# A change to a kernel

A Trainium2 kernel in raw Bass. Each change is traced through the code before it is run; then its result is given, and at the end why.

## The inputs

From the reference program:

~~~python
kernel_name = 'mk_gnn_ffn_d1_gnn_r32_7d39a7'
_drawn_inputs = setup_inputs
def setup_inputs(seed: int=0):
    np.random.seed(seed)
    _w = jnp.asarray
    def _rec_inputs():
        import jax
        import jax.numpy as jnp
        _gk = jax.random.key(seed)
        x = -0.0002117 + 1 * jax.random.normal(jax.random.fold_in(_gk, 1), (3125, 256), jnp.float32)
        src = jax.random.randint(jax.random.fold_in(_gk, 2), (50000,), 0, 3125, jnp.int32)
        dst = jax.random.randint(jax.random.fold_in(_gk, 3), (50000,), 0, 3125, jnp.int32)
        _o = jnp.argsort(dst, stable=True)
        src = src[_o]
        dst = dst[_o]
        return (x, src, dst)
    x, src, dst = _rec_inputs()
    def _L0_gnn_setup():
        import jax, jax.numpy as jnp
        import numpy as np
        N_NODES = 3125
        N_EDGES = 100000
        D = 256
        key = jax.random.key(seed)
        ks = jax.random.split(key, 6)
        x = jax.random.normal(ks[0], (N_NODES, D), dtype=jnp.float32)
        edge_src = jax.random.randint(ks[1], (N_EDGES,), 0, N_NODES, dtype=jnp.int32)
        edge_dst = jax.random.randint(ks[2], (N_EDGES,), 0, N_NODES, dtype=jnp.int32)
        w = jnp.ones((1,), dtype=jnp.float32) * 3.0
        W1 = jax.random.normal(ks[3], (64, D), dtype=jnp.float32) * 0.05
        W2 = jax.random.normal(ks[4], (32, 64), dtype=jnp.float32) * 0.1
        W3 = jax.random.normal(ks[5], (D, 32), dtype=jnp.float32) * 0.1
        return {'x': x, 'edge_src': edge_src, 'edge_dst': edge_dst, 'w': w, 'W1': W1, 'W2': W2, 'W3': W3}
    _L0_gnn_all = _L0_gnn_setup()
    _L0_gnn_in = {k: v for k, v in _L0_gnn_all.items() if k in ('w', 'W1', 'W2', 'W3')}
    del _L0_gnn_all
    def _L0_ffn_setup():
        import jax, jax.numpy as jnp
        import numpy as np
        TOP_K = 2
        key = jax.random.key(seed)
        ks = jax.random.split(key, 4)
        B, L, D, H, E = (8, 128, 256, 1024, 8)
        s = 0.02
        return {'x': jax.random.normal(ks[0], (B, L, D), jnp.float32), 'Wg': jax.random.normal(ks[1], (D, E), jnp.float32) * s, 'bg': jnp.zeros((E,), jnp.float32), 'W1': jax.random.normal(ks[2], (E, D, H), jnp.float32) * s, 'b1': jnp.zeros((E, H), jnp.float32), 'W2': jax.random.normal(ks[3], (E, H, D), jnp.float32) * s, 'b2': jnp.zeros((E, D), jnp.float32)}
    _L0_ffn_all = _L0_ffn_setup()
    _L0_ffn_in = {k: v for k, v in _L0_ffn_all.items() if k in ('Wg', 'bg', 'W1', 'b1', 'W2', 'b2')}
    del _L0_ffn_all
    return {'x': x, 'src': src, 'dst': dst, 'L0_gnn_w': _L0_gnn_in['w'], 'L0_gnn_W1': _L0_gnn_in['W1'], 'L0_gnn_W2': _L0_gnn_in['W2'], 'L0_gnn_W3': _L0_gnn_in['W3'], 'L0_ffn_Wg': _L0_ffn_in['Wg'], 'L0_ffn_bg': _L0_ffn_in['bg'], 'L0_ffn_W1': _L0_ffn_in['W1'], 'L0_ffn_b1': _L0_ffn_in['b1'], 'L0_ffn_W2': _L0_ffn_in['W2'], 'L0_ffn_b2': _L0_ffn_in['b2']}
def setup_inputs(seed=0):
    import zlib
    import numpy as np
    out = dict(_drawn_inputs(seed))
    spreads = {'L0_ffn_bg': (0.0, 0.328), 'L0_ffn_b1': (0.0, 0.633), 'L0_ffn_b2': (0.0, 0.1)}
    factors = {}
    for name, (base, spread) in spreads.items():
        noise = np.random.default_rng([zlib.crc32(name.encode()), seed]).standard_normal(out[name].shape)
        drawn = base * np.exp(spread * noise) if base else spread * noise
        out[name] = jnp.asarray(drawn.astype(out[name].dtype))
    for name, factor in factors.items():
        out[name] = (out[name] * factor).astype(out[name].dtype)
    return out
~~~

## The kernel

This version passes the check below. Parts that the changes do not touch are left out, as marked.

~~~python
from contextlib import ExitStack
import concourse.bass as bass
from concourse import mybir
P = 128
NODES, D, EDGES = 3125, 256, 50000
F1, F2 = 64, 32
EXPERTS, HID, TOPK = 8, 1024, 2
TILES = -(-NODES // P)
ROWS = TILES * P
TAIL = NODES - (TILES - 1) * P
GROUP = 5
GROUPS = TILES // GROUP
UNROLL = 8
EDGE_TILES = -(-EDGES // (P * UNROLL)) * UNROLL
EDGE_LOOPS = EDGE_TILES // UNROLL
HOT_RING = 4
BANK = 512
SLOT_TILES = (TOPK * NODES + EXPERTS * (P - 1)) // P
CHUNK = 1024
CHUNKS = 2 * EXPERTS * D * HID // (P * CHUNK)
HALF = CHUNK // 2
CENTER = NODES // 2
EPS = 1e-5
Z_SCALE, X_SCALE, W_SCALE, H_SCALE = 2.0**5, 2.0**11, 2.0**8, 2.0**4
PADDED_POSITION = 65536.0
def gnn_moe(nc, x, src, dst, w, w1gT, w2gT, w3gT, wg, bg, weights, b1, b2, out):
    fp32, fp16, i32 = mybir.dt.float32, mybir.dt.float16, mybir.dt.int32
    ALU, ACT, AX = mybir.AluOpType, mybir.ActivationFunctionType, mybir.AxisListType
    z_table = nc.dram_tensor("z_table", (ROWS, P), fp16).ap()
    x_table = nc.dram_tensor("x_table", (ROWS + P, 2 * D), fp16).ap()
    total = nc.dram_tensor("total", (ROWS + P, D), fp32).ap()
    ctx = ExitStack()
    with ctx:
        def sb(name, shape, dt=fp32):
            return ctx.enter_context(nc.sbuf_tensor(name, shape, dt))
        def sem(name):
            return ctx.enter_context(nc.semaphore(name))
        w_hi = sb("w_hi", [P, CHUNKS * 1024], fp16)
        w_lo = sb("w_lo", [P, CHUNKS * 1024], fp16)
        shared = sb("shared", [P, EXPERTS * HID])
        hot = shared[:, 0:HOT_RING * 1564].bitcast(fp16).rearrange("p (r n) -> p r n", r=HOT_RING)
        node_iota = shared[:, HOT_RING * 1564:HOT_RING * 1564 + 1564].bitcast(fp16)[:, 0:NODES]
        agg_sb = shared[:, 0:ROWS]
        b1_rep = shared[:, :]
        xs = sb("xs", [P, TILES, D])
        z32 = sb("z32", [P, TILES, F1])
        stage = sb("stage", [P, 2, HALF])
        z_rows = sb("z_rows", [P, UNROLL, P], fp16)
        src_i = sb("src_i", [P, EDGE_TILES], i32)
        dst_i = sb("dst_i", [P, EDGE_TILES], i32)
        src_f = src_i[:, :].bitcast(fp32)
        dst_slot = sb("dst_slot", [P, UNROLL], i32)
        spare = w_lo[:, (CHUNKS - 16) * 1024:].bitcast(fp32)
        xn = spare[:, 0:GROUP * D].rearrange("p (j d) -> p j d", j=GROUP)
        xnT = [spare[:, n * GROUP * D:(n + 1) * GROUP * D].rearrange("p (j d) -> p j d", j=GROUP) for n in (1, 2)]
        z_tab = spare[:, 3 * GROUP * D:3 * GROUP * D + TILES * F1].bitcast(fp16).rearrange(
            "p (i c) -> p i c", i=TILES)
        hid1T = shared[:, ROWS:ROWS + GROUP * P]
        x_tab = shared[:, 0:TILES * D].bitcast(fp16).rearrange("p (i c) -> p i c", i=TILES)
        xn2T = [a.rearrange("p (j d) -> p j d", j=GROUP)
                for a in (shared[:, TILES * D:(TILES + GROUP) * D],
                          z32[:, :, :].rearrange("p i f -> p (i f)")[:, 0:GROUP * D])]
        hid2T = stage[:, :, :].rearrange("p s n -> p (s n)")[:, 0:GROUP * P // 2].bitcast(fp16)
        h3_sb = [shared[:, ROWS + GROUP * P + n * GROUP * D:ROWS + GROUP * P + (n + 1) * GROUP * D] for n in range(2)]
        z_now = stage[:, :, :].rearrange("p s n -> p (s n)")[:, GROUP * P:GROUP * P + GROUP * F1].rearrange(
            "p (j f) -> p j f", j=GROUP)
        w1g = sb("w1g", [P, 2, F1])
        w2g = sb("w2g", [F1, P])
        w3g = sb("w3g", [3 * F2, D])
        w3_parts = sb("w3_parts", [3 * F2, D], fp16)
        wgate = sb("wgate", [P, 2, EXPERTS])
        bg_rep = sb("bg_rep", [P, EXPERTS])
        w_rep = sb("w_rep", [P, 1])
        ident = sb("ident", [P, P])
        ident16 = sb("ident16", [P, P], fp16)
        w_ident = sb("w_ident", [P, P])
        fold = sb("fold", [P, F1])
        zero16 = sb("zero16", [P, P], fp16)
        eps_t = sb("eps_t", [P, 1])
        unread = sb("unread", [P, 1])
        bn = sb("bn", [P, TILES, 6])
        mv = sb("mv", [P, TILES, 2])
        std = sb("std", [P, TILES])
        rstd = sb("rstd", [P, TILES])
        nmr = sb("nmr", [P, TILES])
        rstd1 = sb("rstd1", [P, TILES])
        xs_flat = xs[:, :, :].rearrange("p i d -> p (i d)")
        TE = TILES * EXPERTS
        used = [0]
        def part(n):
            a = used[0]
            used[0] += n
            return xs_flat[:, a:a + n]
        def te(ap):
            return ap.rearrange("p (i e) -> p i e", e=EXPERTS)
        logits, eq, cand, first1, first2, logits2, both, tmp = (part(TE) for _ in range(8))
        total_em, scan_em, pos_all, tmp2 = (part(TE) for _ in range(4))
        ones_te = part(TE)
        v1, i1, v2, i2, dlt, ex, s1 = (part(TILES) for _ in range(7))
        gate2 = part(TOPK * TILES)
        pos2 = part(TOPK * TILES)
        pos_i = part(TOPK * TILES).bitcast(i32)
        hi_i = part(TOPK * TILES).bitcast(i32)
        lo_i = part(TOPK * TILES).bitcast(i32)
        hi_f, lo_f = part(TOPK * TILES), part(TOPK * TILES)
        tot_e, n_tiles, c_tiles, off_e, off2_e = (part(EXPERTS) for _ in range(5))
        n_int, n_int2 = part(EXPERTS).bitcast(i32), part(EXPERTS).bitcast(i32)
        tile_ge = stage[:, 1, 0:SLOT_TILES * EXPERTS]
        tile_e = part(SLOT_TILES)
        z_flat = z32[:, :, :].rearrange("p i f -> p (i f)")
        SLOT_COLS = 5
        lo_hot, hot_hi, val_hi = (part(2 * SLOT_COLS * n) for n in (P, SLOT_TILES, 2 * SLOT_TILES))
        lo_hot = lo_hot.rearrange("p (s c n) -> p s c n", s=2, c=SLOT_COLS)
        hot_hi = hot_hi.rearrange("p (s c n) -> p s c n", s=2, c=SLOT_COLS)
        val_hi = val_hi.rearrange("p (s c v n) -> p s c v n", s=2, c=SLOT_COLS, v=2)
        slot_row1, is_pad, pad_f = (z_flat[:, 1024 + n * SLOT_TILES:1024 + (n + 1) * SLOT_TILES] for n in range(3))
        e_iota = sb("e_iota", [P, EXPERTS])
        valid = sb("valid", [P, TILES])
        pad_pos = sb("pad_pos", [P, TILES])
        rows_flat = z_rows[:, :, :].rearrange("p j c -> p (j c)").bitcast(fp32)
        lo_iota = rows_flat[:, 0:P]
        hi_iota = sb("hi_iota", [P, SLOT_TILES])
        row_iota = sb("row_iota", [P, TOPK * TILES])
        trash_iota = sb("trash_iota", [P, 1])
        before = rows_flat[:, P:2 * P]
        ones = rows_flat[:, 2 * P:3 * P]
        slot_row = sb("slot_row", [P, SLOT_TILES], i32)
        slot_gate = sb("slot_gate", [P, SLOT_TILES])
        tile_expert = sb("tile_expert", [P, SLOT_TILES], i32)
        tile_base = sb("tile_base", [P, SLOT_TILES], i32)
        tok_slot = sb("tok_slot", [P, 1], i32)
        dest_slot = sb("dest_slot", [P, 1], i32)
        b2_rep = xs_flat[:, TILES * D - EXPERTS * D:]
        hb = xs_flat[:, TILES * D - EXPERTS * D - HID:TILES * D - EXPERTS * D]
        assert used[0] <= TILES * D, used
        hid32 = stage[:, :, :].rearrange("p s n -> p (s n)")
        y_a = rows_flat[:, 0:D]
        y_b = rows_flat[:, D:2 * D]
        x_rows = z_flat[:, 0:D].bitcast(fp16)
        xT = z_flat[:, D:2 * D].bitcast(fp16)
        hT_hi = xs_flat[:, 0:HID // 2].bitcast(fp16)
        hT_lo = xs_flat[:, HID // 2:HID].bitcast(fp16)
        ps = ctx.enter_context(nc.psum_tensor("ps", [P, 8 * BANK], fp32))
        ps_t = [ps[:, j * BANK:j * BANK + D] for j in range(GROUP)]
        ps_z = [ps[:, b * BANK:b * BANK + GROUP * F1] for b in (5, 6)]
        ps_agg = ps[:, 0:NODES]
        ps_idle = ps[:, 3 * BANK:4 * BANK]
        ps_u = ps[0:F1, 0:GROUP * P]
        ps_h2 = ps[:, 2 * BANK:2 * BANK + GROUP * P]
        ps_h3 = ps[:, 4 * BANK:4 * BANK + GROUP * D]
        ps_gate = ps[:, 7 * BANK:7 * BANK + TE]
        ps_count = ps[:, 0:2 * TE]
        ps_slot = ps[:, BANK:BANK + 2 * SLOT_TILES]
        ps_hid = ps[:, 0:HID]
        ps_hT = ps[:, 2 * BANK:2 * BANK + HID]
        ps_xT = ps[:, 4 * BANK:4 * BANK + D].bitcast(fp16)
        ps_y = ps[:, 5 * BANK:5 * BANK + D]
        S = {n: sem(n) for n in (
            "table_loaded w3_hi_ok w3_ok h2_hi h3_sb_ok z_now_ok const2 rstd1_ok zero_rows params_in edges_in consts zeros const_chain stats aggr std_ok rstd_ok nmr_ok xn_ok "
            "xs_ok xnT_ps xnT_sb z_ps z32_ok z_hi z_lo z_stored src_ok wident_ok idx_copied "
            "hot_ok edge_done w_hi_ok w_lo_ok agg_copied u_ps h1_ok h2_ps h2_ok h3_ps x1_ok "
            "stats2 aggr2 std2_ok rstd2_ok nmr2_ok xn2_ok xn2T_ps xn2T_sb gates_ps x_hi x_lo "
            "x_stored chain exp_in exp_ok counts_in counts_ps lo_hot_ok values_ok hot_hi_ok pair_done slots_ps "
            "tables_ok biases_in biases2_in tok_gathered tok_ps tok_sb hid_ps hb_ok gelu_ok hT_ps hT_hi_ok "
            "hT_lo_ok y_ps y_a_ok y_ok y_scattered tok_idx dest_idx out_stored"
        ).split()}
        held = {e.engine: sem(f"held{n}") for n, e in enumerate((nc.gpsimd, nc.vector))}
        z_in = [sem(f"z_in{j}") for j in range(UNROLL)]
        w_in = [sem(f"w_in{s}") for s in range(2)]
        x_in = [sem(f"x_in{g}") for g in range(GROUPS)]
        x1_stored = [sem(f"x1_stored{g}") for g in range(GROUPS)]
        table_z = z_table.rearrange("(i p) c -> p i c", p=P)
        table_x = x_table.rearrange("(i p) c -> p i c", p=P)
        table_x1 = total.rearrange("(i p) c -> p i c", p=P)
        wflat = weights.rearrange("(q p) n -> q p n", p=P)
        full = TILES - 1
        BATCHES_1 = (slice(0, 3 * GROUP), slice(3 * GROUP, TILES))
        BATCHES_2 = (slice(0, 3 * GROUP), slice(3 * GROUP, TILES))
        PARAMS = 10
        def zeros_wide(n):
            return zero16[:, 0:1].broadcast_to([P, n])
        def bcast(ap, n):
            return ap.rearrange("p (o k) -> p o k", o=1).broadcast_to([P, n, ap.shape[1]])
        def bcast_in(ap, n):
            return ap.rearrange("p (k o) -> p k o", o=1).broadcast_to([P, ap.shape[1], n])
        def peeled(eng, n):
            yield 0
            with eng.Fori(1, n) as i:
                yield i
        def freed(eng, name, n):
            if not (isinstance(n, int) and n <= 0):
                eng.wait_ge(S[name], n)
        def hold(eng):
            eng.sem_inc(held[eng.engine], 1)
        block = ctx.enter_context(nc.Block())
        @block.sync
        def _(sp):
            for g in range(GROUPS):
                tiles = slice(g * GROUP, min((g + 1) * GROUP, full))
                sp.dma_start(xs[:, tiles, :], x[tiles.start * P:tiles.stop * P, :].rearrange(
                    "(i p) d -> p i d", p=P)).then_inc(x_in[g], 16)
            sp.wait_ge(S["zeros"], 1)
            sp.dma_start(xs[0:TAIL, full, :], x[full * P:NODES, :]).then_inc(x_in[GROUPS - 1], 16)
            sp.dma_start(w1g[:, :, :], w1gT.rearrange("(c p) f -> p c f", p=P)).then_inc(S["params_in"], 16)
            for n in range(3):
                sp.dma_start(w2g[:, n * F2:(n + 1) * F2], w2gT).then_inc(S["params_in"], 16)
                sp.dma_start(w3g[n * F2:(n + 1) * F2, :], w3gT).then_inc(S["params_in"], 16)
            sp.dma_start(wgate[:, :, :], wg.rearrange("(c p) e -> p c e", p=P)).then_inc(S["params_in"], 16)
            sp.dma_start(bg_rep[:, :], bg.rearrange("(o e) -> o e", o=1).broadcast_to([P, EXPERTS])).then_inc(S["params_in"], 16)
            sp.dma_start(w_rep[:, :], w.rearrange("(o e) -> o e", o=1).broadcast_to([P, 1])).then_inc(S["params_in"], 16)
            sp.dma_start(src_i[:, :], src).then_inc(S["edges_in"], 16)
            sp.dma_start(dst_i[:, :], dst).then_inc(S["edges_in"], 16)
            with sp.Fori(0, GROUPS) as g:
                sp.wait_ge(S["z_lo"], g + 1)
                sp.dma_start(table_z[:, bass.ds(g * GROUP, GROUP), :],
                             z_tab[:, bass.ds(g * GROUP, GROUP), :]).then_inc(S["z_stored"], 16)
            for s in range(2):
                sp.dma_start(stage[:, s, :], wflat[0, :, s * HALF:(s + 1) * HALF]).then_inc(w_in[s], 16)
            with sp.Fori(1, CHUNKS) as i:
                for s in range(2):
                    sp.wait_ge(S["w_lo_ok"], 2 * i + (s - 1))
                    sp.dma_start(stage[:, s, :], wflat[bass.ds(i, 1), :, s * HALF:(s + 1) * HALF].rearrange(
                        "q p n -> p (q n)")).then_inc(w_in[s], 16)
            sp.wait_ge(S["zeros"], 4)
            zeros32 = zero16[:, :].bitcast(fp32)
            for table, n in ((x_table.bitcast(fp32), D), (total, D)):
                sp.dma_start(table[ROWS:, :].rearrange("p (a b) -> p a b", b=P // 2),
                             zeros32.rearrange("p (o b) -> p o b", o=1).broadcast_to([P, n * 2 // P, P // 2])
                             ).then_inc(S["zero_rows"], 16)
            for g in range(GROUPS):
                group = slice(g * GROUP, (g + 1) * GROUP)
                sp.wait_ge(S["x1_ok"], g + 1)
                sp.dma_start(table_x1[:, group, :], xs[:, group, :]).then_inc(x1_stored[g], 16)
            with sp.Fori(0, GROUPS) as g:
                sp.wait_ge(S["x_lo"], g + 1)
                sp.dma_start(table_x[:, bass.ds(g * GROUP, GROUP), :],
                             x_tab[:, bass.ds(g * GROUP, GROUP), :]).then_inc(S["x_stored"], 16)
            sp.wait_ge(S["gates_ps"], GROUPS)
            sp.wait_ge(S["x_stored"], 16 * GROUPS)
            sp.dma_start(b1_rep, b1.rearrange("(o n) -> o n", o=1).broadcast_to([P, EXPERTS * HID])).then_inc(S["biases_in"], 16)
            sp.wait_ge(S["slots_ps"], 1)
            sp.dma_start(b2_rep, b2.rearrange("(o n) -> o n", o=1).broadcast_to([P, EXPERTS * D])).then_inc(S["biases2_in"], 16)
            sp.wait_ge(S["y_scattered"], 16 * SLOT_TILES)
            sp.dma_start(out.rearrange("n d -> (n d)").rearrange("(k m) -> k m", k=P),
                         total[0:NODES, :].rearrange("n d -> (n d)").rearrange("(k m) -> k m", k=P)
                         ).then_inc(S["out_stored"], 16)
            sp.wait_ge(S["out_stored"], 16)
        @block.gpsimd
        def _(pool):
            pool.memset(ident[:, :], 0.0).then_inc(S["const_chain"], 1)
            pool.memset(ident16[:, :], 0.0).then_inc(S["const_chain"], 1)
            pool.memset(fold[:, :], 0.0).then_inc(S["const_chain"], 1)
            pool.memset(valid[:, :], 1.0).then_inc(S["const_chain"], 1)
            pool.memset(pad_pos[:, :], 0.0).then_inc(S["const_chain"], 1)
            pool.wait_ge(S["const_chain"], 5)
            def select(ap, op, fill, base, pattern, mult):
                pool.affine_select(out=ap, in_=ap, compare_op=op, fill=fill, base=base,
                                   pattern=pattern, channel_multiplier=mult).then_inc(S["const_chain"], 1)
            select(ident[:, :], ALU.not_equal, 1.0, 0, [[-1, P]], 1)
            select(ident16[:, :], ALU.not_equal, 1.0, 0, [[-1, P]], 1)
            select(fold[:, :], ALU.not_equal, 1.0, 0, [[-1, F1]], 1)
            select(valid[:, full:TILES], ALU.is_gt, 0.0, TAIL, [[0, 1]], -1)
            select(pad_pos[:, full:TILES], ALU.is_gt, PADDED_POSITION, TAIL, [[0, 1]], -1)
            pool.wait_ge(S["const_chain"], 10)
            select(fold[:, :], ALU.not_equal, 1.0, -F1, [[-1, F1]], 1)
            imprecise = dict(allow_small_or_imprecise_dtypes=True)
            for ap, pattern, base, mult in (
                (node_iota, [[1, NODES]], -CENTER, 0),
                (e_iota[:, :], [[1, EXPERTS]], -EXPERTS, 0),
                (hi_iota[:, :], [[1, SLOT_TILES]], 0, 0),
                (row_iota[:, :], [[0, TOPK], [P, TILES]], 1, 1),
                (trash_iota[:, :], [[0, 1]], ROWS + 1, 1),
            ):
                pool.iota(ap, pattern=pattern, base=base, channel_multiplier=mult, **imprecise).then_inc(S["const_chain"], 1)
            pool.wait_ge(S["const_chain"], 16)
            pool.memset(dest_slot[:, :], 0).then_inc(S["consts"], 1)
            pool.wait_ge(S["edges_in"], 32)
            pool.wait_ge(S["z_stored"], 16 * GROUPS)
            with pool.Fori(0, EDGE_LOOPS) as i:
                for j in range(UNROLL):
                    pool.wait_ge(S["idx_copied"], UNROLL * i + (j + 1))
                    hold(pool)
                    pool.indirect_dma_start(
                        out=z_rows[:, j, :], out_offset=None, in_=z_table,
                        in_offset=bass.IndirectOffsetOnAxis(ap=dst_slot[:, j:j + 1], axis=0)).then_inc(z_in[j], 16)
            pool.wait_ge(S["w_lo_ok"], 2 * CHUNKS)
            for g in peeled(pool, GROUPS):
                freed(pool, "u_ps", g)
                pool.tensor_copy(z_now[:, :, :], z32[:, bass.ds(g * GROUP, GROUP), :]).then_inc(S["z_now_ok"], 1)
            pool.wait_ge(S["edge_done"], EDGE_TILES + UNROLL + 1)
            pool.memset(ones, 1.0).then_inc(S["const2"], 1)
            pool.memset(before, 1.0).then_inc(S["const2"], 1)
            pool.iota(lo_iota, pattern=[[1, P]], base=0, channel_multiplier=0, **imprecise).then_inc(S["const2"], 1)
            pool.wait_ge(S["const2"], 2)
            pool.affine_select(out=before, in_=before, compare_op=ALU.is_gt, fill=0.0, base=0,
                               pattern=[[1, P]], channel_multiplier=-1).then_inc(S["const2"], 1)
            pool.sem_inc(S["values_ok"], 4)
            with pool.Fori(0, TOPK * TILES // (2 * SLOT_COLS)) as i:
                for s in range(2):
                    cols = bass.ds(i * (2 * SLOT_COLS) + s * SLOT_COLS, SLOT_COLS)
                    pool.wait_ge(S["pair_done"], 2 * i + (s + 1))
                    pool.wait_ge(S["hot_hi_ok"], 2 * i + (s + 1))
                    for v, values in enumerate((row_iota, gate2)):
                        pool.tensor_tensor(val_hi[:, s, :, v, :], hot_hi[:, s], bcast_in(values[:, cols], SLOT_TILES),
                                           ALU.mult).then_inc(S["values_ok"], 1)
            pool.wait_ge(S["tables_ok"], 1)
            pool.wait_ge(S["x_stored"], 16 * GROUPS)
            pool.wait_ge(S["zero_rows"], 32)
            def gather(t):
                pool.tensor_copy(tok_slot[:, :], slot_row[:, bass.ds(t, 1)]).then_inc(S["tok_idx"], 1)
                pool.wait_ge(S["tok_idx"], t + 1)
                hold(pool)
                pool.indirect_dma_start(
                    out=x_rows, out_offset=None, in_=x_table,
                    in_offset=bass.IndirectOffsetOnAxis(ap=tok_slot[:, 0:1], axis=0)).then_inc(S["tok_gathered"], 16)
            def scatter(t):
                freed(pool, "y_scattered", 16 * t)
                pool.tensor_copy(dest_slot[:, :], slot_row[:, bass.ds(t, 1)]).then_inc(S["dest_idx"], 1)
                pool.wait_ge(S["dest_idx"], t + 1)
                pool.wait_ge(S["y_ok"], t + 1)
                hold(pool)
                pool.indirect_dma_start(
                    out=total, out_offset=bass.IndirectOffsetOnAxis(ap=dest_slot[:, 0:1], axis=0),
                    in_=y_b, in_offset=None, compute_op=ALU.add).then_inc(S["y_scattered"], 16)
# ... lines 325 to 335 left out
        def _(dve):
# ... lines 337 to 340 left out
            def stats(g, names):
                n_stats, n_aggr = names
                for i in range(g * GROUP, (g + 1) * GROUP):
                    dve.bn_stats(bn[:, i, :], xs[:, i, :]).then_inc(S[n_stats], 1)
                dve.wait_ge(S[n_stats], (g + 1) * GROUP)
                for i in range(g * GROUP, (g + 1) * GROUP):
                    dve.bn_aggr(mv[:, i, :], bn[:, i, :]).then_inc(S[n_aggr], 1)
            def scales(batches, b, n_std, n_rstd, n_nmr):
                part = batches[b]
                dve.wait_ge(S[n_std], b + 1)
                dve.reciprocal(rstd[:, part], std[:, part]).then_inc(S[n_rstd], 1)
                dve.wait_ge(S[n_rstd], b + 1)
                dve.scalar_tensor_tensor(nmr[:, part], mv[:, part, 0], -1.0, rstd[:, part],
                                         ALU.mult, ALU.mult).then_inc(S[n_nmr], 1)
                dve.wait_ge(S[n_nmr], b + 1)
            def normalize(g):
                for j in range(GROUP):
                    i = bass.ds(g * GROUP + j, 1)
                    freed(dve, "xnT_ps", GROUP * g + (j + 1 - GROUP))
                    dve.tensor_scalar(xn[:, j, :], xs[:, i, :].rearrange("p i d -> p (i d)"),
                                      rstd[:, i], nmr[:, i], ALU.mult, ALU.add).then_inc(S["xn_ok"], 1)
            def x_stats(g):
                dve.wait_ge(x_in[g], 32 if g == GROUPS - 1 else 16)
                stats(g, ("stats", "aggr"))
            def z_halves(g):
                group = slice(g * GROUP, (g + 1) * GROUP)
                dve.wait_ge(S["z_ps"], g + 1)
                pz = ps_z[g % 2].rearrange("p (j f) -> p j f", f=F1)
                dve.tensor_scalar(z32[:, group, :], pz, Z_SCALE, None, ALU.mult).then_inc(S["z32_ok"], 1)
                dve.tensor_scalar(z_tab[:, group, 0:F1], pz, Z_SCALE, None, ALU.mult).then_inc(S["z_hi"], 1)
                dve.wait_ge(S["z32_ok"], g + 1)
                dve.wait_ge(S["z_hi"], g + 1)
                dve.tensor_tensor(z_tab[:, group, F1:P], z32[:, group, :], z_tab[:, group, 0:F1],
                                  ALU.subtract).then_inc(S["z_lo"], 1)
# ... lines 375 to 402 left out
            def one_hots(i):
                for j in range(UNROLL):
                    dve.wait_ge(S["edge_done"], UNROLL * i + (j + 1 + UNROLL - HOT_RING))
                    dve.tensor_scalar(hot[:, j % HOT_RING, 0:NODES], node_iota,
                                      src_f[:, bass.ds(i * UNROLL + j, 1)], None,
                                      ALU.is_equal).then_inc(S["hot_ok"], 1)
# ... lines 409 to 415 left out
            with dve.Fori(CHUNKS, EDGE_LOOPS) as i:
                one_hots(i)
            half = 3 * BANK
            dve.wait_ge(S["edge_done"], EDGE_TILES + UNROLL + 1)
            dve.memset(agg_sb[:, NODES:ROWS], 0.0).then_inc(S["agg_copied"], 1)
            dve.tensor_copy(agg_sb[:, half:NODES], ps_agg[:, half:NODES]).then_inc(S["agg_copied"], 1)
            def low_h2(g):
                low = slice(F2, 2 * F2)
                dve.wait_ge(S["h2_hi"], g + 1)
                dve.scalar_tensor_tensor(hid2T[low, :], ps_h2[low, :], 0.0, hid2T[low, :],
                                         ALU.max, ALU.subtract).then_inc(S["h2_ok"], 1)
            def x1_rows(g):
                rows = xs[:, g * GROUP:(g + 1) * GROUP, :].rearrange("p j d -> p (j d)")
                dve.wait_ge(S["h3_sb_ok"], g + 1)
                dve.tensor_tensor(rows, h3_sb[g % 2], rows, ALU.add).then_inc(S["x1_ok"], 1)
                dve.wait_ge(S["x1_ok"], g + 1)
                stats(g, ("stats2", "aggr2"))
            def x_low(g):
                group = slice(g * GROUP, (g + 1) * GROUP)
                dve.wait_ge(S["x_hi"], g + 1)
                dve.scalar_tensor_tensor(x_tab[:, group, D:2 * D], xs[:, group, :], X_SCALE, x_tab[:, group, 0:D],
                                         ALU.mult, ALU.subtract).then_inc(S["x_lo"], 1)
            def normalize_x1(g):
                dve.wait_ge(x1_stored[g], 16)
                for i in range(g * GROUP, (g + 1) * GROUP):
                    dve.tensor_scalar(xs[:, i, :], xs[:, i, :], rstd[:, i:i + 1], nmr[:, i:i + 1],
                                      ALU.mult, ALU.add).then_inc(S["xn2_ok"], 1)
# ... lines 443 to 457 left out
            def step(ins):
                chain[0] += 1
                ins.then_inc(S["chain"], 1)
                dve.wait_ge(S["chain"], chain[0])
# ... lines 462 to 466 left out
            def first_of(values, v, idx, mask):
                step(dve.tensor_reduce(v, te(values), AX.X, ALU.max))
                step(dve.tensor_tensor(te(eq), te(values), bcast_in(v, EXPERTS), ALU.is_equal))
                step(dve.scalar_tensor_tensor(te(cand), te(eq), -float(EXPERTS), e_b, ALU.mult, ALU.add))
                step(dve.tensor_reduce(idx, te(cand), AX.X, ALU.min))
                step(dve.tensor_scalar(idx, idx, float(EXPERTS), None, ALU.add))
                step(dve.tensor_tensor(te(mask), e_b, bcast_in(idx, EXPERTS), ALU.is_equal))
# ... lines 474 to 528 left out
            def copy_xT(t):
                dve.wait_ge(S["tok_ps"], t + 1)
                dve.tensor_copy(xT, ps_xT).then_inc(S["tok_sb"], 1)
            def add_b1(t):
                ex_t = dve.value_load(tile_expert[0:1, bass.ds(t, 1)], min_val=0, max_val=EXPERTS - 1)
                dve.wait_ge(S["hid_ps"], t + 1)
                dve.scalar_tensor_tensor(hb, ps_hid, 1.0 / (X_SCALE * W_SCALE), b1_rep[:, bass.ds(ex_t * HID, HID)],
                                         ALU.mult, ALU.add).then_inc(S["hb_ok"], 1)
            def low_half(t):
                dve.wait_ge(S["hT_hi_ok"], t + 1)
                dve.scalar_tensor_tensor(hT_lo, ps_hT, H_SCALE, hT_hi, ALU.mult, ALU.subtract).then_inc(S["hT_lo_ok"], 1)
            def add_b2(t):
                ex_t = dve.value_load(tile_expert[0:1, bass.ds(t, 1)], min_val=0, max_val=EXPERTS - 1)
                dve.wait_ge(S["y_ps"], t + 1)
                freed(dve, "y_ok", t)
                dve.scalar_tensor_tensor(y_a, ps_y, 1.0 / (H_SCALE * W_SCALE), b2_rep[:, bass.ds(ex_t * D, D)],
                                         ALU.mult, ALU.add).then_inc(S["y_a_ok"], 1)
# ... lines 546 to 562 left out
        def _(act):
            act.wait_ge(S["zeros"], 4)
            def load_table(function):
                act.activation(unread[:, :], eps_t[:, :], function).then_inc(S["table_loaded"], 1)
            def deviations(part, n_aggr, n_std):
                act.wait_ge(S[n_aggr], part.stop)
                act.activation(std[:, part], mv[:, part, 1], ACT.Sqrt, bias=eps_t[:, 0:1]).then_inc(S[n_std], 1)
            load_table(ACT.Sqrt)
            deviations(BATCHES_1[0], "aggr", "std_ok")
            def copy_transposed(g, target, names, buffers=1):
                n_ps, n_sb, n_free = names
                freed(act, n_free, g + 1 - buffers)
                for j in range(GROUP):
                    act.wait_ge(S[n_ps], GROUP * g + (j + 1))
                    act.activation(target[:, j, :], ps_t[j], ACT.Copy).then_inc(S[n_sb], 1)
            for g in range(GROUPS):
                copy_transposed(g, xnT[g % 2], ("xnT_ps", "xnT_sb", "z_ps"), 2)
                if g == 2:
                    deviations(BATCHES_1[1], "aggr", "std_ok")
            act.wait_ge(S["z_stored"], 16 * GROUPS)
            def indices(i):
                for j in range(UNROLL):
                    act.wait_ge(S["edge_done"], UNROLL * i + (j + 1))
                    act.activation(dst_slot[:, j:j + 1], dst_i[:, bass.ds(i * UNROLL + j, 1)],
                                   ACT.Copy).then_inc(S["idx_copied"], 1)
            act.wait_ge(S["edges_in"], 32)
            act.wait_ge(S["rstd1_ok"], 1)
            with act.Fori(0, CHUNKS) as i:
                indices(i)
                for s in range(2):
                    act.wait_ge(w_in[s], 16 * i + 16)
                    act.activation(w_hi[:, bass.ds(i * CHUNK + s * HALF, HALF)], stage[:, s, :], ACT.Copy,
                                   scale=W_SCALE).then_inc(S["w_hi_ok"], 1)
            with act.Fori(CHUNKS, CHUNKS + GROUPS) as i:
                indices(i)
                for j in range(GROUP):
                    at = bass.ds((i - CHUNKS) * GROUP + j, 1)
                    row = xs[:, at, :].rearrange("p i d -> p (i d)")
                    act.activation(row, row, ACT.Identity, bias=nmr[:, at], scale=rstd1[:, at]).then_inc(S["xs_ok"], 1)
            with act.Fori(CHUNKS + GROUPS, EDGE_LOOPS) as i:
                indices(i)
            half = 3 * BANK
            act.wait_ge(S["edge_done"], EDGE_TILES + UNROLL + 1)
            act.activation(agg_sb[:, 0:half], ps_agg[:, 0:half], ACT.Copy).then_inc(S["agg_copied"], 1)
            act.wait_ge(S["w_lo_ok"], 2 * CHUNKS)
            def h3_rows(g):
                act.wait_ge(S["h3_ps"], g + 1)
                freed(act, "x1_ok", g - 1)
                act.activation(h3_sb[g % 2], ps_h3, ACT.Relu, scale=1.0 / (H_SCALE * W_SCALE)).then_inc(S["h3_sb_ok"], 1)
            for g in range(GROUPS):
                act.wait_ge(S["u_ps"], g + 1)
                freed(act, "h2_ps", g)
                act.activation(hid1T[0:F1, :], ps_u, ACT.Relu, scale=H_SCALE / Z_SCALE).then_inc(S["h1_ok"], 1)
                act.wait_ge(S["h2_ps"], g + 1)
                freed(act, "h3_ps", g)
                act.activation(hid2T[0:3 * F2, :], ps_h2[0:3 * F2, :], ACT.Relu).then_inc(S["h2_hi"], 1)
                if g > 0:
                    h3_rows(g - 1)
            deviations(BATCHES_2[0], "aggr2", "std2_ok")
            h3_rows(GROUPS - 1)
            for g in range(GROUPS):
                group = slice(g * GROUP, (g + 1) * GROUP)
                copy_transposed(g, xn2T[g % 2], ("xn2T_ps", "xn2T_sb", "gates_ps"), 2)
                if g == 1:
                    deviations(BATCHES_2[1], "aggr2", "std2_ok")
                act.activation(x_tab[:, group, 0:D], xs[:, group, :], ACT.Copy, scale=X_SCALE).then_inc(S["x_hi"], 1)
            act.wait_ge(S["exp_in"], 1)
            act.activation(ex, dlt, ACT.Exp).then_inc(S["exp_ok"], 1)
            act.wait_ge(S["table_loaded"], 1)
            load_table(ACT.Gelu)
            def gelu(t):
                act.wait_ge(S["hb_ok"], t + 1)
                freed(act, "hT_ps", t)
                act.activation(hid32, hb, ACT.Gelu).then_inc(S["gelu_ok"], 1)
            def high_half(t):
                act.wait_ge(S["hT_ps"], t + 1)
                act.activation(hT_hi, ps_hT, ACT.Copy, scale=H_SCALE).then_inc(S["hT_hi_ok"], 1)
            def weigh(t):
                act.wait_ge(S["y_a_ok"], t + 1)
                freed(act, "y_scattered", 16 * t)
                act.activation(y_b, y_a, ACT.Copy, scale=slot_gate[:, bass.ds(t, 1)]).then_inc(S["y_ok"], 1)
            act.wait_ge(S["x_stored"], 16 * GROUPS)
            gelu(0)
            for t in peeled(act, SLOT_TILES - 1):
                high_half(t)
                gelu(t + 1)
                weigh(t)
            high_half(SLOT_TILES - 1)
            weigh(SLOT_TILES - 1)
        @block.tensor
        def _(pe):
            def keep_busy(n):
                with pe.Fori(0, n) as _i:
                    pe.matmul(ps_idle, zero16[:, 0:P], zeros_wide(BANK), start=True, stop=True)
            pe.wait_ge(S["zeros"], 4)
            keep_busy(26)
            pe.wait_ge(S["consts"], 1)
            def transposes(g, rows, names, banks=range(GROUP)):
                n_rows, n_ps, n_sb = names
                for j in banks:
                    pe.wait_ge(S[n_rows], GROUP * g + (j + 1))
                    freed(pe, n_sb, GROUP * g + (j + 1 - GROUP))
                    for c in range(2):
                        last = pe.transpose(ps_t[j][:, c * P:(c + 1) * P], rows[:, j, c * P:(c + 1) * P], ident[:, :])
                    last.then_inc(S[n_ps], 1)
            def z_product(g):
                freed(pe, "z_lo", g - 1)
                for j in range(GROUP):
                    pe.wait_ge(S["xnT_sb"], GROUP * g + (j + 1))
                    for c in range(2):
                        last = pe.matmul(ps_z[g % 2][:, j * F1:(j + 1) * F1], xnT[g % 2][:, j, c * P:(c + 1) * P],
                                         w1g[:, c, :], start=c == 0, stop=c == 1)
                last.then_inc(S["z_ps"], 1)
            transposes(0, xn, ("xn_ok", "xnT_ps", "xnT_sb"))
            pe.wait_ge(S["params_in"], 16 * PARAMS)
            for g in range(GROUPS - 1):
                transposes(g + 1, xn, ("xn_ok", "xnT_ps", "xnT_sb"))
                z_product(g)
            z_product(GROUPS - 1)
            banks = [(a, min(a + BANK, NODES)) for a in range(0, NODES, BANK)]
            pe.wait_ge(S["zeros"], 4)
            pe.wait_ge(S["z_lo"], GROUPS)
            for a, b in banks:
                last = pe.matmul(ps_agg[:, a:b], zero16[:, 0:P], zeros_wide(b - a), start=True, stop=False,
                                 skip_group_check=True)
            last.then_inc(S["edge_done"], UNROLL)
            with pe.Fori(0, EDGE_LOOPS) as i:
                for j in range(UNROLL):
                    pe.wait_ge(z_in[j], 16 * i + 16)
                    pe.wait_ge(S["hot_ok"], UNROLL * i + (j + 1))
                    for a, b in banks:
                        last = pe.matmul(ps_agg[:, a:b], z_rows[:, j, :], hot[:, j % HOT_RING, a:b],
                                         start=False, stop=False, skip_group_check=True)
                    last.then_inc(S["edge_done"], 1)
            for a, b in banks:
                last = pe.matmul(ps_agg[:, a:b], zero16[:, 0:P], zeros_wide(b - a), start=False, stop=True,
                                 skip_group_check=True)
            last.then_inc(S["edge_done"], 1)
            pe.wait_ge(S["wident_ok"], 1)
            pe.wait_ge(S["w3_ok"], 1)
            pe.wait_ge(S["agg_copied"], 3)
            def fold_halves(g):
                freed(pe, "h1_ok", g)
                pe.wait_ge(S["z_now_ok"], g + 1)
                for j in range(GROUP):
                    pe.matmul(ps_u[:, j * P:(j + 1) * P], fold[:, :], agg_sb[:, bass.ds(g * GROUP * P + j * P, P)],
                              start=True, stop=False)
                    last = pe.matmul(ps_u[:, j * P:(j + 1) * P], z_now[:, j, :], w_ident[:, :], start=False, stop=True)
                last.then_inc(S["u_ps"], 1)
            def middle(g):
                pe.wait_ge(S["h1_ok"], g + 1)
                freed(pe, "h2_ok", g)
                pe.matmul(ps_h2[:, 0:BANK], w2g[:, :], hid1T[0:F1, 0:BANK], start=True, stop=True)
                pe.matmul(ps_h2[:, BANK:], w2g[:, :], hid1T[0:F1, BANK:], start=True, stop=True).then_inc(S["h2_ps"], 1)
            def widen(g):
                pe.wait_ge(S["h2_ok"], g + 1)
                freed(pe, "h3_sb_ok", g)
                for j in range(GROUP):
                    last = pe.matmul(ps_h3[:, j * D:(j + 1) * D], hid2T[0:3 * F2, j * P:(j + 1) * P], w3_parts[:, :],
                                     start=True, stop=True)
                last.then_inc(S["h3_ps"], 1)
            fold_halves(0)
            for g in peeled(pe, GROUPS - 1):
                middle(g)
                fold_halves(g + 1)
                widen(g)
            middle(GROUPS - 1)
            widen(GROUPS - 1)
            rows_of = lambda g: xs[:, g * GROUP:(g + 1) * GROUP, :]
            names2 = ("xn2_ok", "xn2T_ps", "xn2T_sb")
            def gates(g):
                for j in range(GROUP):
                    at = (g * GROUP + j) * EXPERTS
                    pe.wait_ge(S["xn2T_sb"], GROUP * g + (j + 1))
                    for c in range(2):
                        last = pe.matmul(ps_gate[:, at:at + EXPERTS], xn2T[g % 2][:, j, c * P:(c + 1) * P], wgate[:, c, :],
                                         start=c == 0, stop=c == 1)
                last.then_inc(S["gates_ps"], 1)
            pe.wait_ge(S["h2_ok"], GROUPS)
            keep_busy(8)
            transposes(0, rows_of(0), names2, range(GROUP - 1))
            pe.wait_ge(S["h3_sb_ok"], GROUPS)
            transposes(0, rows_of(0), names2, range(GROUP - 1, GROUP))
            for g in range(GROUPS):
                if g + 1 < GROUPS:
                    transposes(g + 1, rows_of(g + 1), names2)
                gates(g)
            pe.wait_ge(S["counts_in"], 1)
            pe.wait_ge(S["const2"], 4)
            pe.matmul(ps_count[:, 0:TE], before, tmp, start=True, stop=True)
            pe.matmul(ps_count[:, TE:], ones, tmp, start=True, stop=True).then_inc(S["counts_ps"], 1)
            keep_busy(24)
            pe.matmul(ps_slot, zero16[:, 0:P], zeros_wide(2 * SLOT_TILES), start=True, stop=False,
                      skip_group_check=True).then_inc(S["pair_done"], 2)
            with pe.Fori(0, TOPK * TILES // (2 * SLOT_COLS)) as i:
                for s in range(2):
                    pe.wait_ge(S["lo_hot_ok"], 2 * i + (s + 1))
                    pe.wait_ge(S["values_ok"], 4 * i + 2 * (s + 3))
                    for c in range(SLOT_COLS):
                        last = pe.matmul(ps_slot, lo_hot[:, s, c, :], val_hi[:, s, c].rearrange("p v n -> p (v n)"),
                                         start=False, stop=False, skip_group_check=True)
                    last.then_inc(S["pair_done"], 1)
            pe.matmul(ps_slot, zero16[:, 0:P], zeros_wide(2 * SLOT_TILES), start=False, stop=True,
                      skip_group_check=True).then_inc(S["slots_ps"], 1)
            def transpose_tokens(t):
                pe.wait_ge(S["tok_gathered"], 16 * t + 16)
                freed(pe, "tok_sb", t)
                for c in range(4):
                    last = pe.transpose(ps_xT[:, c * P:(c + 1) * P], x_rows[:, c * P:(c + 1) * P], ident16[:, :])
                last.then_inc(S["tok_ps"], 1)
            def first_product(t):
                base = pe.value_load(tile_base[0:1, bass.ds(t, 1)], min_val=0, max_val=(EXPERTS - 1) * 2 * HID)
                pe.wait_ge(S["tok_sb"], t + 1)
                freed(pe, "hb_ok", t)
                for half in range(2):
                    o = ps_hid[:, half * BANK:(half + 1) * BANK]
                    for c in range(2):
                        at = bass.ds(base + (c * HID + half * BANK), BANK)
                        pe.matmul(o, xT[:, c * P:(c + 1) * P], w_hi[:, at], start=c == 0, stop=False)
                        pe.matmul(o, xT[:, (2 + c) * P:(3 + c) * P], w_hi[:, at], start=False, stop=False)
                        last = pe.matmul(o, xT[:, c * P:(c + 1) * P], w_lo[:, at], start=False, stop=c == 1)
                last.then_inc(S["hid_ps"], 1)
            def transpose_hidden(t):
                pe.wait_ge(S["gelu_ok"], t + 1)
                freed(pe, "hT_lo_ok", t)
                for m in range(HID // P):
                    last = pe.transpose(ps_hT[:, m * P:(m + 1) * P], hid32[:, m * P:(m + 1) * P], ident[:, :])
                last.then_inc(S["hT_ps"], 1)
            def second_product(t):
                base = pe.value_load(tile_base[0:1, bass.ds(t, 1)], min_val=0, max_val=(EXPERTS - 1) * 2 * HID)
                pe.wait_ge(S["hT_lo_ok"], t + 1)
                freed(pe, "y_a_ok", t)
                n = HID // P
                for m in range(n):
                    at = bass.ds(base + (CHUNKS // 2 * 1024 + m * D), D)
                    pe.matmul(ps_y, hT_hi[:, m * P:(m + 1) * P], w_hi[:, at], start=m == 0, stop=False)
                    pe.matmul(ps_y, hT_lo[:, m * P:(m + 1) * P], w_hi[:, at], start=False, stop=False)
                    last = pe.matmul(ps_y, hT_hi[:, m * P:(m + 1) * P], w_lo[:, at], start=False, stop=m == n - 1)
                last.then_inc(S["y_ps"], 1)
            keep_busy(12)
            pe.wait_ge(S["tables_ok"], 1)
            pe.wait_ge(S["w_lo_ok"], 2 * CHUNKS)
            transpose_tokens(0)
            first_product(0)
            transpose_tokens(1)
            for t in peeled(pe, SLOT_TILES - 2):
                transpose_hidden(t)
                first_product(t + 1)
                transpose_tokens(t + 2)
                second_product(t)
            transpose_hidden(SLOT_TILES - 2)
            first_product(SLOT_TILES - 1)
            second_product(SLOT_TILES - 2)
            transpose_hidden(SLOT_TILES - 1)
            second_product(SLOT_TILES - 1)
def kernel(**inputs):
    import numpy as np
    import concourse.bacc as bacc
    from concourse.bass_utils import run_bass_kernel_spmd
    def grab(name):
        return np.ascontiguousarray(np.asarray(inputs[name]))
    def edges(name, fill):
        a = np.full((P * EDGE_TILES,), fill, np.int32)
        a[:EDGES] = grab(name)
        return a.reshape(P, EDGE_TILES)
    arrays = {
        "x": grab("x"),
        "src": edges("src", -1),
        "dst": edges("dst", 0),
        "w": grab("L0_gnn_w"),
        "w1gT": np.ascontiguousarray(grab("L0_gnn_W1").T),
        "w2gT": np.ascontiguousarray(grab("L0_gnn_W2").T),
        "w3gT": np.ascontiguousarray(grab("L0_gnn_W3").T),
        "wg": grab("L0_ffn_Wg"),
        "bg": grab("L0_ffn_bg"),
        "weights": np.concatenate([
            grab("L0_ffn_W1").reshape(-1, 1024),
            grab("L0_ffn_W2").reshape(EXPERTS, 2, 4, P, D).transpose(0, 1, 3, 2, 4).reshape(-1, 1024)]),
        "b1": grab("L0_ffn_b1").reshape(-1),
        "b2": grab("L0_ffn_b2").reshape(-1),
    }
    nc = bacc.Bacc("TRN2", target_bir_lowering=False, num_devices=1)
    args = [nc.dram_tensor(f"in_{n}", a.shape, mybir.dt.from_np(a.dtype), kind="ExternalInput").ap()
            for n, a in arrays.items()]
    out = nc.dram_tensor("out_0", (NODES, D), mybir.dt.float32, kind="ExternalOutput").ap()
    gnn_moe(nc, *args, out)
    r = run_bass_kernel_spmd(nc, [{f"in_{n}": a for n, a in arrays.items()}], core_ids=[0])
    return r.results[0]["out_0"]
~~~

## The check

Each version is built for the chip and then run in the instruction-level simulator with its race detector on. The run must end, and the outputs must be finite and agree with the reference within bounds. A version can fail by a data race, a semaphore race, a deadlock, NaN or inf, wrong values, a read of memory that it has not written, or a refusal by the build. The simulator fills memory that was never written with NaN and refuses most reads of bytes that still belong to an earlier tile.

## Change 1, to the kernel above

~~~diff
--- before.py
+++ after.py
@@ -747,6 +747,8 @@
                 if g + 1 < GROUPS:
                     transposes(g + 1, rows_of(g + 1), names2)
                 gates(g)
+                if g < GROUPS - 1:
+                    keep_busy(3)
             pe.wait_ge(S["counts_in"], 1)
             pe.wait_ge(S["const2"], 4)
             pe.matmul(ps_count[:, 0:TE], before, tmp, start=True, stop=True)
~~~

### Trace

1. The diff has one hunk, in the tensor block, in the `for g in range(GROUPS)` loop that interleaves `transposes(g + 1, ...)` and `gates(g)`. It adds `keep_busy(3)` after `gates(g)` for g = 0..3 (GROUPS = TILES // GROUP = 25 // 5 = 5). The call issues three matmuls of `zero16` into `ps_idle`, with no wait and no increment. No semaphore, shape or index of the old code changes.

2. Operands of the new call. `zero16[:, 0:P]` is the stationary operand and `zeros_wide(BANK)` a step-0 broadcast of 512 columns; the output is `ps[:, 3 * BANK:4 * BANK]`, 512 fp32, one 2 KiB bank. That is a legal matmul, the same form as `keep_busy(8)` a few lines above. `zero16` was awaited by `pe.wait_ge(S["zeros"], 4)`, so no unwritten bytes are read.

3. Who else uses bank 3 at this time? `ps_t = [ps[:, j * BANK:j * BANK + D] for j in range(GROUP)]`, so `ps_t[3]` is columns 1536..1791 and `ps_idle` is 1536..2047. The filler covers all of `ps_t[3]`. `ps_gate` is in bank 7 and is not touched.

4. Does `ps_t[3]` hold live data at the new point? First trip, g = 0, on the PE queue: `transposes(1, rows_of(1), names2)` writes banks 0..4 for group 1. Its bank-3 transpose waits `xn2_ok >= 9` and `xn2T_sb >= 4`; its last, j = 4, waits `xn2T_sb >= 5`. It raises `xn2T_ps` to 10. Next `gates(0)` waits `xn2T_sb` up to 5, runs ten small matmuls into bank 7 and increments `gates_ps` to 1. Then the filler writes zeros over bank 3.

5. The reader is ACT: `copy_transposed(g, xn2T[g % 2], ("xn2T_ps", "xn2T_sb", "gates_ps"), 2)`. For group 1 its j = 3 copy `act.activation(target[:, j, :], ps_t[j], ACT.Copy)` waits `xn2T_ps >= 9`, then raises `xn2T_sb` to 9. To be safe the filler would need a PE wait for `xn2T_sb >= 9` before it. The strongest one reached on PE by then is 5, in the transposes of group 1 and in `gates(0)`. Question: does some other semaphore imply the copy? `xn2_ok` up to 10, the most that PE has waited for by then, comes from the vector engine's `normalize_x1` of groups 0 and 1, which does not depend on ACT's copy of group 1. Nothing closes it.

6. Timing of the same trip. After its five copies of group 0, ACT still runs `act.activation(x_tab[:, group, 0:D], ...)`, 1280 elements per partition, before the group-1 copies. The Trainium skill's ScalarE page gives about 0.83 ns per element plus a fixed part, so that is over 1 µs. PE needs only ten matmuls with 8 output columns after `xn2T_sb` reaches 5. The filler therefore tends to land before ACT reads `ps_t[3]`, and zeros would be copied to `xn2T[1]`.

7. Middle trip, g = 2: `transposes(3)` and `gates(2)` reach `xn2T_sb >= 15`, while the bank-3 copy of group 3 gives 19. Same gap. g = 3: the waits reach 20 and the copy of group 4 gives 24. At g = 4 the guard skips the call, and the old wait `counts_in` stands before the next filler.

8. Is the earlier `keep_busy(8)` in the same position? It stands after `pe.wait_ge(S["h2_ok"], GROUPS)`, with `ps_h2` in banks 2 and 3 finished by then, and before any group-0 transpose of this phase. No live transpose stood in bank 3, so that one was ordered.

9. Deadlock check: the new call has no wait and no increment, so every count stays as it was. The `pe.Fori(0, 3)` ends. In-order PE issue covers PE against PE in bank 3: the next `transposes(g + 2)` overwrites after the filler.

10. Weighing. The filler's writes to bank 3 and ACT's read of `ps_t[3]` of group g + 1 are unordered on every schedule; the PSUM page also calls a TensorE write and a ScalarE read of one bank × quadrant a collision. Gate logits would go wrong as a consequence (for tile 3 of a group), but the race is reported at the access itself, in the first trip. The forecast is a data race on PSUM bank 3, with wrong values behind it.

Verdict before the run: it fails with a data race (chance of passing: 3 in 100).

### Result

The version failed with a data race.

~~~text
PsumBankConflict: PSUM bank conflict (core 0): PE WRITE(ps) and the earlier Activation READ(ps) both use PSUM bank 3, partitions 0-31, and nothing orders them: the earlier instruction is Activation instruction #536 and engine PE is only synchronized with Activation instructions through #531.
Prior Instruction I-1711 : ACT Activation wait:S[xn2T_ps]>=9 out=[dt.float32@z32_set+768:[[1600, 128], [1, 256]]] in=[dt.float32@ps_set+1536:[[4096, 128], [1, 256]], 0, 1, 0] func=ActivationFunctionType.Copy  update:S[xn2T_sb]++1
Current Instruction I-2277 :  PE Matmult out=[dt.float32@ps_set+1536:[[4096, 128], [1, 512]]] in=[dt.float16@zero16_set:[[128, 128], [0, 512]], dt.float16@zero16_set:[[128, 128], [1, 128]]] start_tensor_calc=True stop_tensor_calc=True tile_size=(128, 128) tile_position=(0, 0) 
~~~

## Trying a fix

Step 5 found this. Activation #536, waiting `xn2T_ps` >= 9, reads `ps_t[3]` in bank 3; PE is synchronized only through #531, which fits `xn2T_sb` >= 5. The added `keep_busy(3)` needs a free bank: bank 5, since waiting for `xn2T_sb` would leave PE idle.

~~~diff
--- before.py
+++ after.py
@@ -652,7 +652,7 @@
         @block.tensor
         def _(pe):
-            def keep_busy(n):
+            def keep_busy(n, target=ps_idle):
                 with pe.Fori(0, n) as _i:
-                    pe.matmul(ps_idle, zero16[:, 0:P], zeros_wide(BANK), start=True, stop=True)
+                    pe.matmul(target, zero16[:, 0:P], zeros_wide(BANK), start=True, stop=True)
             pe.wait_ge(S["zeros"], 4)
             keep_busy(26)
@@ -749,5 +749,5 @@
                 gates(g)
                 if g < GROUPS - 1:
-                    keep_busy(3)
+                    keep_busy(3, ps[:, 5 * BANK:6 * BANK])
             pe.wait_ge(S["counts_in"], 1)
             pe.wait_ge(S["const2"], 4)
~~~

Bank 5 last held `ps_h3`, and PE has waited `h3_sb_ok` >= `GROUPS` before this loop, so ACT's reads are ordered first. The transposes use banks 0 to 4 and `ps_gate` bank 7. The next printed user, `ps_y`, starts with `start=True` in PE order. No count changes, and the other fillers keep `ps_idle`. The remaining risk is a left-out line that reads bank 5, which seems unlikely. Chance of passing: 95 in 100.

The patched version passed the check.

The pass confirms that the three added matmuls per trip can stay once their output is in bank 5; it was not run on a chip. The patch cures the fault: it adds no wait, keeps all four `keep_busy(3)` calls and gives up nothing of the change. A PE wait for `xn2T_sb` >= `GROUP * (g + 1) + 4` before each call would also order bank 3, but would hold the filler until Activation's copy.

## Why change 1 failed

The deciding rule is the Trainium skill's PSUM page's and the message's: two engines in one bank and quadrant need an order, whatever their addresses. Before the change, the next PE write to bank 3 after group g + 1's transpose was that of `transposes(g + 2, ...)`, whose `freed` wait counts Activation's bank-3 copy; after the last group, `gates(GROUPS - 1)` waits for all the copies.

A chip could be harmed: a PSUM collision if they overlap, or zeros copied if the filler lands first.

The trace in hindsight. The forecast was right. Step 5 decided it, 5 against 9, and step 3 found the bank.

Step 6 is false in "PE needs only ten matmuls with 8 output columns after `xn2T_sb` reaches 5": the two j = 4 transposes of group 1 also wait for 5, and for `xn2_ok >= 10`. Its conclusion, "tends to land before ACT reads", is not borne out: the message names the read as earlier. Step 10's wrong gate logits are therefore possible, but were not seen.

The failing run settles step 5's question: nothing else ordered the copy. The failing run stopped before step 7's later trips; the counts 15 against 19 and 20 against 24 hold. The patched version ran all four filler calls, in bank 5.

To carry over. When filler matmuls are added, check that each access by another engine to the filler's bank and quadrants is ordered against them, whatever its addresses. For an earlier read, compare the semaphore value that PE has waited for with the value that the read raises, and look for an order through other semaphores as well. If the filler is moved to another bank, check each filler call that uses it against the other engines' reads and writes of that bank as well.
